# A change to a kernel

A Trainium2 kernel in raw Bass. Each change is traced through the code before it is run; then its result is given, and at the end why.

## The inputs

From the reference program:

~~~python
kernel_name = 'mk_gnn_preln_d2_gnn_r16_6fbc54'
~~~

The reference program's inputs, by name, type and shape:

~~~text
x: float32 [6250, 64]
src: int32 [200000]
dst: int32 [200000]
edge_attr_16: float32 [200000, 16]
L0_gnn_Wl1: float32 [64, 64]
L0_gnn_Wr1: float32 [64, 64]
L0_gnn_a1: float32 [4, 16]
L0_gnn_b1: float32 [64]
L0_gnn_Wl2: float32 [64, 64]
L0_gnn_Wr2: float32 [64, 64]
L0_gnn_a2: float32 [4, 16]
L0_gnn_b2: float32 [64]
L0_gnn_Wl3: float32 [64, 64]
L0_gnn_Wr3: float32 [64, 64]
L0_gnn_a3: float32 [4, 16]
L0_gnn_b3: float32 [64]
L1_gnn_W_edge: float32 [64, 16]
L1_gnn_b_edge: float32 [64]
L1_gnn_W1: float32 [64, 64]
L1_gnn_b1: float32 [64]
L1_gnn_gamma: float32 [64]
L1_gnn_beta: float32 [64]
L1_gnn_W2: float32 [64, 64]
L1_gnn_b2: float32 [64]
~~~

## The kernel

This version passes the check below. Parts that the changes do not touch are left out, as marked.

~~~python
from contextlib import ExitStack
import numpy as np
import concourse.bass as bass
from concourse import mybir
ALU = mybir.AluOpType
ACT = mybir.ActivationFunctionType
AX = mybir.AxisListType
F32 = mybir.dt.float32
BF16 = mybir.dt.bfloat16
F32R = mybir.dt.float32r
I16 = mybir.dt.int16
I32 = mybir.dt.int32
P = 128
N, C, H, O = 6250, 64, 4, 16
E, KE = 200000, 16
LAYERS = 3
G = 16
J = 1568
TURNS = J // G
# ... lines 20 to 29 stand in the diff
GB = 7
GROUPS = B // GB
EC = tuple(n * P for n in FETCHED)
HOT = tuple(GB * n for n in EC)
ECX, HOTX = max(EC), max(HOT)
PARTS = 2
# ... lines 36 to 41 left out
V = H * HO
TW = C + H
# ... lines 44 to 52 left out
def build(nc, t):
    with ExitStack() as ctx:
        def sb(name, shape, dt=F32):
            return ctx.enter_context(nc.sbuf_tensor("sb_" + name, shape, dt))
        def sem(name):
            return ctx.enter_context(nc.semaphore(name))
        def two(name):
            return [sem(f"{name}{k}") for k in range(2)]
        xl_table = nc.dram_tensor("xl_table", (NB, TW), F32, kind="Internal").ap()
        xr_table = nc.dram_tensor("xr_table", (NB, C), F32, kind="Internal").ap()
        marks = nc.dram_tensor("marks", (EP + NB, C), F32, kind="Internal").ap()
# ... lines 64 to 71 stand in the diff
        x = sb("x", [P, B, C])
# ... lines 73 to 90 left out
        XL = hot_f[1][:, 0:B * TW].rearrange("p (b r) -> p b r", b=B)
# ... lines 92 to 96 left out
        at = PARTS * B * TW
        staged, staged_code = [], []
# ... lines 99 to 103 left out
        left = wide[:, at:at + GB * TW]
        at += GB * TW
        attr = wide[:, at:at + 4 * P].rearrange("p (k e) -> p k e", k=2)
        assert at + 4 * P <= 2 * NB + 256
# ... lines 108 to 114 stand in the diff
        wa = sb("wa", [C, LAYERS, C])
# ... lines 116 to 150 left out
        xl = sb("xl", [P, 2, G, TW])
        mark = sb("mark", [P, 2, G, C])
# ... lines 153 to 158 left out
        lr = sb("lr", [P, G, C])
# ... lines 160 to 162 left out
        v_in = sb("v_in", [P, V, G1])
# ... lines 164 to 177 stand in the diff
        v_denom = v_turn[:, C:V, :]
        v_lin = v_in[:, 0:C, :]
# ... lines 180 to 182 left out
        pG = ctx.enter_context(nc.psum_tensor("pG", [P, MOST, 512], F32))
        pT, pP = pG[:, 0:2, :], pG[:, 2:4, :]
        pB = ctx.enter_context(nc.psum_tensor("pB", [P, 1536], F32))
        xr = pB[:, 0:C * G].rearrange("p (c g) -> p c g", g=G)
        at = C * G
# ... lines 188 to 197 left out
        at = V
# ... lines 199 to 228 left out
        s_code, s_hot, s_wide = two("code_in"), two("one_hot_built"), two("one_hot_widened")
        s_hot_out, s_hot_in = two("one_hot_stored"), two("one_hot_in")
        s_pg, s_sel, s_rows = two("pe_gathered"), two("rows_selected"), two("rows_copied")
        s_parts = sem("xl_parts_ready")
        s_part_steps, s_pick, s_mask = sem("dve_part_steps"), sem("dve_pick_steps"), sem("pick_masks_ready")
        s_idx, s_mark, s_xl = two("idx_in"), two("mark_in"), two("xl_gathered")
        s_passed = sem("waits_passed")
        s_xr_carried, s_xr_begun = sem("xr_carried"), sem("xr_begun")
        s_same, s_xrin, s_xr, s_added = sem("same_spread"), sem("xr_row_turned"), sem("xr_scanned"), sem("s_added")
# ... lines 238 to 260 left out
        def chain(eng, signal, base=0):
# ... lines 262 to 265 left out
            def last():
# ... lines 267 to 272 stand in the diff
            sp.dma_start(dst_i, t["dst_edges"]).then_inc(s_dst, 16)
# ... lines 274 to 280 left out
            sp.dma_start(lane_no[:, :], t["lane_no"].partition_broadcast(P)).then_inc(s_const, 16)
            sp.dma_start(w_gat[:, :, 0:C], t["w_left"]).then_inc(s_weights, 16)
            sp.dma_start(w_gat[:, :, TW:WW], t["w_right"]).then_inc(s_weights, 16)
            sp.dma_start(a_all[:, :], t["a_rows"].partition_broadcast(P)).then_inc(s_weights, 16)
            sp.dma_start(pe_src, t["src_pe_places"]).then_inc(s_src, 16)
            sp.dma_start(pe_src_r, t["src_pe_edges"]).then_inc(s_src, 16)
            sp.wait_ge(s_zero, 1)
            zeros = node_rows.rearrange("p b c -> p (b c)")
            with sp.Fori(0, J * C // (B * C)) as i:
                sp.dma_start(marks_runs[:, bass.ds(i * (B * C), B * C)], zeros[:, 0:B * C]).then_inc(s_filled, 16)
            sp.dma_start(b_all[:, :], t["b_rows"].partition_broadcast(P)).then_inc(s_late, 16)
# ... lines 292 to 294 left out
            sp.dma_start(be_all[:, :], t["b_edge"].partition_broadcast(P)).then_inc(s_late, 16)
            sp.dma_start(b2_all[:, :], t["b2"].partition_broadcast(P)).then_inc(s_late, 16)
# ... lines 297 to 300 left out
            for part in range(3):
# ... lines 302 to 310 stand in the diff
                sp.dma_start(idx[:, k, :], t["src_edges"][:, k * G:(k + 1) * G]).then_inc(s_idx[k], 16)
            def load_mark(turn, k):
                sp.dma_start(mark[:, k].rearrange("p g c -> p (g c)"),
# ... lines 314 to 328 stand in the diff
                sp.dma_start(state_runs[:, bass.ds(turn * (G * ROW), G * ROW)],
                             turn_out[:, k].rearrange("p g r -> p (g r)")).then_inc(s_stored[k], 16)
# ... lines 331 to 358 stand in the diff
                    sp.dma_start(mark[:, k].rearrange("p g c -> p (g c)"),
                                 marks_runs[:, k * (G * C):(k + 1) * (G * C)]).then_inc(s_mark[k], 16)
            tables_out(0)
            for k in range(2):
                sp.wait_ge(s_hot[k], 1)
# ... lines 364 to 412 stand in the diff
                sp.dma_start(xl_table.rearrange("(p b) c -> p b c", p=P)[:, sl, :], XL[:, sl, :]).then_inc(s_tab_l, 16)
            for k in range(2):
# ... lines 415 to 424 stand in the diff
            for g in range(GROUPS):
# ... lines 426 to 430 left out
        def _(pool):
# ... lines 432 to 443 left out
            def turn_gathers(use, k, blocks):
                pool.wait_ge(s_used[k], use)
                pool.wait_ge(s_idx[k], (use + 1) * 16)
                pool.sem_inc(s_passed, 1)
                for j in blocks:
                    gather(xl[:, k, j, :], xl_table, idx[:, k, j:j + 1]).then_inc(s_xl[k], 16)
            with pool.Fori(0, LAYERS) as l:
# ... lines 451 to 455 left out
                pool.wait_ge(s_tab_r, (l + 1) * (16 * GROUPS))
# ... lines 457 to 463 stand in the diff
                pool.wait_ge(s_stored[1], (l + 1) * (16 * PAIRS))
# ... lines 465 to 479 left out
        def share(k, q):
            lo, hi = SHARES[k][q]
# ... lines 482 to 487 left out
        def _(pe):
# ... lines 489 to 494 left out
            def pe_gather(copied, q, k, n=TW):
                pe.wait_ge(s_rows[q], copied)
                pe.sem_inc(s_passed, 1)
                if q and n == TW:
                    pe.wait_ge(s_pg[0], copied + 1)
                    pe.sem_inc(s_passed, 1)
                lo, hi, bank = share(k, q)
                for a in range(lo, hi):
                    for m in range(GB):
                        for part in range(PARTS):
                            rows = xl_part[part][:, m * GB * TW:(m + 1) * GB * TW].rearrange("p (b c) -> p b c", b=GB)
                            product = pe.matmul(pG[:, bank + a - lo, 0:GB * n], hot[k][:, m, a * P:(a + 1) * P], rows[:, :, 0:n],
                                                start=(m == 0 and part == 0), stop=(m == GB - 1 and part == PARTS - 1))
                product.then_inc(s_pg[q], 1)
# ... lines 509 to 516 left out
            def attention_layer(l, first):
# ... lines 518 to 533 left out
                if first:
                    pe.wait_ge(s_rank, 1)
                    pe.matmul(pB[:, 512:513], next_lane[:, :], ranks_f[:, 0, B - 1:B], start=True, stop=True).then_inc(s_rank, 1)
                    pe.wait_ge(s_fix_map, 1)
# ... lines 538 to 549 stand in the diff
                pe.transpose(pT[0:V, 0, P:2 * P], fin_m[:].rearrange("p o h -> p (o h)"), ident[:, :]).then_inc(s_finT, 1)
# ... lines 551 to 561 left out
            pe.wait_ge(s_parts, (LAYERS + 1) * GROUPS)
# ... lines 563 to 571 stand in the diff
                    for q in range(2):
                        for half in range(2):
                            rows = slice(half * 64, half * 64 + 64)
# ... lines 575 to 583 stand in the diff
# ... lines 584 to 612 left out
        def _(act):
            def copy(out, in_):
                return act.activation(out, in_, ACT.Copy)
# ... lines 616 to 622 left out
# ... lines 623 to 633 stand in the diff
                act.wait_ge(s_xr, scanned)
                copy(same_c[:, :, 1:G], same[:, bass.ds(turn, 1), 2:G1].to_broadcast([P, C, G - 1])).then_inc(s_same, 1)
            def spread_neg(turn):
# ... lines 637 to 643 stand in the diff
                act.wait_ge(s_pg[q], used)
                act.sem_inc(s_passed, 1)
                lo, hi, bank = share(k, q)
                copy(hot[k][:, :, lo * P:hi * P], staged[k][:, :, lo * P:hi * P]).then_inc(s_wide[q], 1)
            def widen_both(ready, filled, used, k, n=TW):
# ... lines 649 to 665 stand in the diff
            def hand_out_first(first_done, k):
                act.wait_ge(s_first_sums, first_done)
                copy(turn_out[:, k, :, 0:SUMS[2]], s_run[:, 0:SUMS[2], 1:G1].rearrange("p v g -> p g v"))
            def hand_out(all_done, k, lo=0):
                act.wait_ge(s_sums, all_done)
                copy(turn_out[:, k, :, lo:V], s_run[:, lo:V, 1:G1].rearrange("p v g -> p g v")).then_inc(s_out, 1)
            def hand_out_linear(all_done, stored, turn, k):
                act.wait_ge(s_sums, all_done)
                act.wait_ge(s_stored[k], stored)
                rows = turn_out[:, k].rearrange("p g r -> p (g r)")[:, 0:G * C]
                copy(rows.rearrange("p (g c) -> p g c", g=G), lin_run[:, :, 1:G1].rearrange("p c g -> p g c")).then_inc(s_out, 1)
                act.wait_ge(s_out, all_done)
                act.dma_start(agg_runs[:, bass.ds(turn * (G * C), G * C)], rows).then_inc(s_stored[k], 16)
# ... lines 679 to 682 left out
            def sums_carry():
                copy(v_in[:, :, 0:1], s_run[:, :, G:G1])
            def attention_turn(l, i, k, fresh=False, ahead=3):
# ... lines 686 to 691 stand in the diff
                    copy(xr_carry[:, :].unsqueeze(2), xr[:, :, G - 1:G]).then_inc(s_xr_carried, 1)
# ... lines 693 to 700 left out
                else:
                    act.wait_ge(s_xr_carried, l * (TURNS - 1) + turn + 1)
                    act.sem_inc(s_passed, 1)
# ... lines 704 to 718 stand in the diff
                else:
                    sums_carry()
                    hand_out_max(use * 16, k)
# ... lines 722 to 724 left out
            def attention_layer(l, fresh):
                for g in range(GROUPS):
                    act.wait_ge(s_hT, l * GROUPS + (g + 1))
                    copy(hT[:, 0:4, :], pT[0:C, 0, :].rearrange("p (i q) -> p i q", i=4))
                    copy(hT[:, 4:GB, :], pT[0:C, 1, 0:3 * P].rearrange("p (i q) -> p i q", i=3)).then_inc(s_hTc, 1)
                    act.wait_ge(s_pp, l * GROUPS + (g + 1))
                    for lo, both in ((0, pG[:, 2, 0:3 * WW]), (3, pG[:, 3, 0:3 * WW]), (6, pB[:, 0:WW])):
                        both = both.rearrange("p (i q) -> p i q", q=WW)
                        n = both.shape[1]
                        copy(XL[:, g * GB + lo:g * GB + lo + n, :], both[:, :, 0:TW])
                        ins = copy(XR[:, g * GB + lo:g * GB + lo + n, :], both[:, :, TW:WW])
                    ins.then_inc(s_xlxr, 1)
# ... lines 737 to 767 stand in the diff
                    for k in range(2):
                        attention_turn(l, i, k, fresh=fresh)
                for ahead in (3, 2, 1, 0):
# ... lines 771 to 779 left out
            def low_part(g):
                act.wait_ge(s_left, g + 1)
                copy(xl_part[1][:, g * GB * TW:(g + 1) * GB * TW], left).then_inc(s_parts, 1)
            for g in range(GROUPS):
# ... lines 784 to 791 left out
                copy(xl_part[0][:, g * GB * TW:(g + 1) * GB * TW], XL[:, sl, :].rearrange("p b c -> p (b c)")).then_inc(s_high, 1)
            low_part(GROUPS - 1)
            def relu_rows(turn, turn_all):
                act.wait_ge(s_sums, turn_all)
                copy(same_part.rearrange("p (c g) -> p c g", g=G1), same[:, bass.ds(turn, 1), :].to_broadcast([P, LIN_SUMS[1], G1]))
                copy(v_lin[:, :, 0:1], lin_run[:, :, G:G1]).then_inc(s_same, 1)
                act.wait_ge(s_lin, turn + 1)
                act.activation(v_lin[:, :, 1:G1], s[:].rearrange("p g c -> p c g"), ACT.Relu).then_inc(s_lin_relu, 1)
            def linear_turn(i, k, first=False, last=False):
# ... lines 801 to 821 stand in the diff
# ... lines 822 to 833 left out
            for g in range(GROUPS):
                act.wait_ge(s_zT, g + 1)
                copy(zT[:, g * GB * P:(g * GB + 4) * P], pT[0:C, 0, :])
                copy(zT[:, (g * GB + 4) * P:(g + 1) * GB * P], pT[0:C, 1, 0:3 * P]).then_inc(s_zTc, 1)
# ... lines 838 to 852 left out
        def _(dve):
# ... lines 854 to 979 left out
            def build_one_hot(built, k):
                dve.wait_ge(s_code[k], (built + 1) * 16)
                dve.sem_inc(s_passed, 1)
                ts(staged[k].rearrange("p m e -> p (m e)"), staged_code[k], code_no[:, 0:1], None, ALU.is_equal).then_inc(s_hot[k], 1)
            def select_stage(k, q, stage, width=TW):
                lo, hi, bank = share(k, q)
                n = (3, 2, 1)[stage] * width
                at = (4, 2, 1)[stage] * width
                rows = pG[:, bank:bank + hi - lo, :]
                return dve.copy_predicated(rows[:, :, 0:n], over(pick_turn[:, k, stage, lo:hi], n), rows[:, :, at:at + n])
            def select_rows(gathered, masked, selects, k, q, width=TW):
                dve.wait_ge(s_mask, masked)
                dve.sem_inc(s_passed, 1)
                dve.wait_ge(s_pg[q], gathered)
                dve.sem_inc(s_passed, 1)
                select_stage(k, q, 0, width).then_inc(s_pick, 1)
                dve.wait_ge(s_pick, selects * 2 + 1)
                dve.sem_inc(s_passed, 1)
                select_stage(k, q, 1, width).then_inc(s_pick, 1)
                dve.wait_ge(s_pick, selects * 2 + 2)
                dve.sem_inc(s_passed, 1)
                select_stage(k, q, 2, width).then_inc(s_sel[q], 1)
            def cut_parts(g, base):
                done, last, steps = chain(dve, s_part_steps, base + g * 2)
                src = XL[:, g * GB:(g + 1) * GB, :].rearrange("p b c -> p (b c)")
# ... lines 1005 to 1008 left out
            def begin_xr(turn_all, turn, k, carried):
                dve.wait_ge(s_xrin, turn_all + 1)
# ... lines 1011 to 1022 left out
            def linear_sums(turn_all):
                dve.wait_ge(s_out, turn_all)
                for lo, hi in zip(LIN_SUMS[:-2], LIN_SUMS[1:-1]):
                    scan_sums(same_part, lo, hi)
                scan_sums(same_part, LIN_SUMS[-2], LIN_SUMS[-1]).then_inc(s_sums, 1)
            def attention_turn(l, i, k, last=False, build=False):
# ... lines 1029 to 1039 stand in the diff
                e_turn = e_in[:, 0, :, 1:G1]
                done(red(e_turn.rearrange("p h g -> p g h"), lr[:].rearrange("p g (h o) -> p g h o", h=H), AX.X, ALU.add)); steps_done()
                done(tt(e_turn, e_turn, xl[:, k, :, C:TW].rearrange("p g h -> p h g"), ALU.add)); steps_done()
# ... lines 1043 to 1049 left out
                if last:
# ... lines 1051 to 1053 left out
                    dve.wait_ge(s_used[k], use + 1)
# ... lines 1055 to 1058 left out
                    scan_sums(f_flat, SUMS[1], SUMS[2]).then_inc(s_first_sums, 1)
# ... lines 1060 to 1069 stand in the diff
                    dve.wait_ge(s_v, turn_all)
                    tt(v_g[:].rearrange("p g (h o) -> p g h o", h=H), xl_heads, weights, ALU.mult).then_inc(s_used[k], 1)
                    dve.wait_ge(s_pick, picks + 1)
                    dve.sem_inc(s_passed, 1)
                    select_stage(1 - k, 0, 1).then_inc(s_pick, 1)
                    begin_xr(turn_all + 1, bass.ds(turn + 1, 1), 1 - k, l * (TURNS - 1) + turn + 1)
                    dve.wait_ge(s_pick, picks + 2)
# ... lines 1077 to 1085 stand in the diff
                    dve.wait_ge(s_v, turn_all + 1)
                    dve.wait_ge(s_out, turn_all)
                    scan_sums(f_flat, SUMS[0], SUMS[1])
                    dve.wait_ge(s_pick, picks + 3)
# ... lines 1090 to 1092 left out
                    dve.wait_ge(s_pick, picks + 4)
# ... lines 1094 to 1098 left out
            def attention_layer(l, build, nodes=True):
                for g in range(GROUPS):
                    dve.wait_ge(s_xlxr, l * GROUPS + (g + 1))
                    cut_parts(g, l * (2 * GROUPS))
# ... lines 1103 to 1118 stand in the diff
                attention_turn(l, PAIRS - 2, 0, build=build)
# ... lines 1120 to 1131 left out
            def fix_group(l, g, n=V):
# ... lines 1133 to 1137 left out
                dve.copy_predicated(node_rows[:, sl, 0:n], over(fix_mask[:, sl].bitcast(I32), n), pF[:, :, 0:n]).then_inc(s_fixed, 1)
# ... lines 1139 to 1168 left out
            def node_groups(l):
                cp(row_p, b_all[:, bass.ds(l * C, C)])
                done, last, steps = chain(dve, s_node, l * K_NODE)
                for g in range(GROUPS):
# ... lines 1173 to 1180 left out
                    ts(h[:, sl, :], h[:, sl, :], floor_all[:, bass.ds(l, 1)], None, ALU.max).then_inc(s_h, 1)
# ... lines 1182 to 1193 left out
            def left_part(g):
                dve.wait_ge(s_high, g + 1)
                dve.wait_ge(s_parts, LAYERS * GROUPS + g)
                src = XL[:, g * GB:(g + 1) * GB, :].rearrange("p b c -> p (b c)")
                tt(left, src, xl_part[0][:, g * GB * TW:(g + 1) * GB * TW].bitcast(F32), ALU.subtract).then_inc(s_left, 1)
# ... lines 1199 to 1226 left out
            left_part(GROUPS - 1)
# ... lines 1228 to 1243 stand in the diff
                dve.sem_inc(s_used[k], 1)
# ... lines 1245 to 1306 left out
def kernel(**inputs):
# ... lines 1308 to 1313 left out
    src = np.zeros(EP, np.int32)
# ... lines 1315 to 1318 left out
    dst[-1] = N + 1
# ... lines 1320 to 1325 stand in the diff
        "dst_edges": dst[1:1 + EP].reshape(P, J),
        "dst_before": dst[0:EP].reshape(P, J),
        "dst_next_run": dst[1 + J::J].reshape(P, 1),
# ... lines 1329 to 1337 left out
# ... lines 1338 to 1345 stand in the diff
        "run_no": (np.arange(P, dtype=np.float32) * J).reshape(P, 1),
        "lane_no": np.arange(P, dtype=np.float32),
# ... lines 1348 to 1354 left out
~~~

## The check

Each version is built for the chip and then run in the instruction-level simulator with its race detector on. The run must end, and the outputs must be finite and agree with the reference within bounds. A version can fail by a data race, a semaphore race, a deadlock, NaN or inf, wrong values, a read of memory that it has not written, or a refusal by the build. The simulator fills memory that was never written with NaN and refuses most reads of bytes that still belong to an earlier tile. The race detector takes semaphore waits and drains, with what follows from them, as order. Queue order serves between TensorE's matmuls and transposes, except in the row-tile case below; on another engine it does not order a compute instruction's write after an earlier compute instruction's read, whatever the distance. It also counts as data races, when nothing orders them, two engines on one PSUM bank and 32-partition quadrant, reads included; two matmuls from different row tiles of one tiling mode into one bank and quadrant; and two Pool instructions in which different Q7 cores both read or both write the same 16 partitions, the cores being counted from each operand's start partition. A wait on an engine's compute instruction covers its earlier compute instructions. Most reads of SBUF or PSUM bytes last written under another tensor's name are refused, padding included.

## Change 1, to the kernel above

~~~diff
--- before.py
+++ after.py
@@ -20,10 +20,13 @@
 PAIRS = TURNS // 2
 FETCHED = (4, 5)
 PAIR = sum(FETCHED)
+STEPS = TURNS + 2
+STEP_PAIRS = PAIRS + 1
 MOST = max(FETCHED)
 SHARES = tuple(((0, n - 2), (n - 2, n)) for n in FETCHED)
 SHARE_BANK = (0, MOST - 2)
 GD = tuple(G - n for n in FETCHED)
+AHEAD_AT = tuple(GD[0] - PAIR + k * FETCHED[0] for k in range(2))
 EP = P * J
 B = 49
 NB = P * B
@@ -64,8 +67,8 @@
         state_rows = nc.dram_tensor("state_rows", (EP + 1, ROW), F32, kind="Internal").ap()
         agg_rows = nc.dram_tensor("agg_rows", (EP + 1, C), F32, kind="Internal").ap()
         splitters = nc.dram_tensor("splitters", (SROWS,), I32, kind="Internal").ap()
-        codes = nc.dram_tensor("codes", (TURNS, HOTX), I16, kind="Internal").ap()
-        hots = nc.dram_tensor("hots", (TURNS, P, HOTX), BF16, kind="Internal").ap()
+        codes = nc.dram_tensor("codes", (STEPS, HOTX), I16, kind="Internal").ap()
+        hots = nc.dram_tensor("hots", (STEPS, P, HOTX), BF16, kind="Internal").ap()
         marks_runs = marks[0:EP, :].rearrange("(p j) c -> p (j c)", p=P)
         state_runs = state_rows[0:EP, :].rearrange("(p j) c -> p (j c)", p=P)
         agg_runs = agg_rows[0:EP, :].rearrange("(p j) c -> p (j c)", p=P)
@@ -108,7 +111,7 @@
         ident = sb("ident", [P, P])
         node_no = sb("node_no", [P, B])
         code_no = sb("code_no", [P, 1])
-        pick = sb("pick", [P, 3, PAIRS * PAIR])
+        pick = sb("pick", [P, 3, STEP_PAIRS * PAIR])
         pick_turn = sb("pick_turn", [P, 2, 3, MOST], I32)
         run_no = sb("run_no", [P, 1])
         w_gat = sb("w_gat", [C, LAYERS, WW])
@@ -164,14 +167,14 @@
         v_g = sb("v_g", [P, G, C])
         s_run = sb("s_run", [P, V, G1])
         turn_out = sb("turn_out", [P, 2, G, ROW])
-        pe_src = s[0:TURNS].rearrange("p g c -> p (g c)")[:, 0:ECX].bitcast(I32)
-        pe_tmp = lr[0:TURNS].rearrange("p g c -> p (g c)")[:, 0:ECX]
+        pe_src = s[0:STEPS].rearrange("p g c -> p (g c)")[:, 0:ECX].bitcast(I32)
+        pe_tmp = lr[0:STEPS].rearrange("p g c -> p (g c)")[:, 0:ECX]
         out_flat = turn_out[:].rearrange("p k g r -> p (k g r)")
-        src_r = out_flat[:, 0:3 * PAIRS * PAIR].rearrange("p (a n) -> p a n", a=3)
-        pe_codes = [xl[0:TURNS, 1].rearrange("p g c -> p (g c)")[:, 0:3 * ECX // 2].bitcast(I16),
-                    v_g[0:TURNS].rearrange("p g c -> p (g c)")[:, 0:3 * ECX // 2].bitcast(I16),
-                    out_flat[0:TURNS, 3 * PAIRS * PAIR + 1:3 * PAIRS * PAIR + 1 + ECX // 2].bitcast(I16)]
-        pe_src_r = v_in[:].rearrange("p v g -> p (v g)")[:, 0:PAIRS * PAIR].bitcast(I32)
+        src_r = out_flat[:, 0:3 * STEP_PAIRS * PAIR].rearrange("p (a n) -> p a n", a=3)
+        pe_codes = [xl[0:STEPS, 1].rearrange("p g c -> p (g c)")[:, 0:3 * ECX // 2].bitcast(I16),
+                    v_g[0:STEPS].rearrange("p g c -> p (g c)")[:, 0:3 * ECX // 2].bitcast(I16),
+                    out_flat[0:STEPS, 3 * STEP_PAIRS * PAIR:3 * STEP_PAIRS * PAIR + ECX // 2].bitcast(I16)]
+        pe_src_r = v_in[:].rearrange("p v g -> p (v g)")[:, 0:STEP_PAIRS * PAIR].bitcast(I32)
         src_r_flat = src_r[:, 0, :]
         v_turn = v_in[:, :, 1:G1]
         v_heads = v_turn[:, 0:C, :].rearrange("p (o h) g -> p g h o", h=H)
@@ -267,6 +270,9 @@
                 eng.wait_ge(signal, base + count[0])
             return done, last, count
         K_TURN, K_ENDS, K_NODE = 5, 10, 4 * GROUPS
+        LAYER_ROWS = tuple(16 * (PAIRS * GD[k] - (PAIR, 0)[k]) for k in range(2))
+        def rows_of(l, before, k):
+            return l * LAYER_ROWS[k] + before * (16 * GD[k]) + 16 * (AHEAD_AT[0], GD[1])[k]
         block = ctx.enter_context(nc.Block())
         @block.sync
         def _(sp):
@@ -302,9 +308,9 @@
                 sp.dma_start(codes[:, 3 * part * ECX:min(3 * part + 3, GB) * ECX], pe_codes[part]).then_inc(s_code_out, 16)
             sp.wait_ge(s_code_out, 48)
             sp.wait_ge(s_index, 1)
-            def code_row(turn, k):
+            def code_row(step, k):
                 sp.dma_start(staged_code[k].rearrange("p (m e) -> p m e", m=GB),
-                             codes[bass.ds(turn, 1), :].rearrange("a (m e) -> (a m) e", m=GB)[:, ECX - EC[k]:ECX].partition_broadcast(P)
+                             codes[bass.ds(step, 1), :].rearrange("a (m e) -> (a m) e", m=GB)[:, ECX - EC[k]:ECX].partition_broadcast(P)
                              ).then_inc(s_code[k], 16)
             for k in range(2):
                 code_row(k, k)
@@ -314,15 +320,15 @@
                              marks_runs[:, bass.ds(turn * (G * C), G * C)]).then_inc(s_mark[k], 16)
             def load_attr(turn, k):
                 sp.dma_start(attr[:, k, :], t["attr_t"][bass.ds(turn, 1)].rearrange("a p q -> (a p) q")).then_inc(s_attr[k], 16)
-            def next_idx(gathered, turn, k):
-                sp.wait_ge(s_xl[k], gathered * (16 * GD[k]))
+            def next_idx(l, before, turn, k):
+                sp.wait_ge(s_xl[k], rows_of(l, before, k))
                 sp.sem_inc(s_passed, 1)
                 load_idx(turn, k)
             def load_idx(turn, k):
                 sp.dma_start(idx[:, k, :], t["src_edges"][:, bass.ds(turn * G, G)]).then_inc(s_idx[k], 16)
-            def load_hot(turn, k):
+            def load_hot(step, k):
                 sp.dma_start(staged[k].rearrange("p m e -> p (m e)"),
-                             hots[bass.ds(turn, 1)].rearrange("a p e -> (a p) e")[:, 0:HOT[k]]).then_inc(s_hot_in[k], 16)
+                             hots[bass.ds(step, 1)].rearrange("a p e -> (a p) e")[:, 0:HOT[k]]).then_inc(s_hot_in[k], 16)
             def store_turn(turn_all, turn, k):
                 sp.wait_ge(s_out, turn_all + 1)
                 sp.sem_inc(s_passed, 1)
@@ -331,28 +337,29 @@
             def next_mark(turn_all, ahead, k):
                 sp.wait_ge(s_xr, turn_all + 1)
                 load_mark(ahead, k)
-            def next_hot(turn_all, ahead, k):
-                sp.wait_ge(s_wide[1], turn_all + 2)
+            def next_hot(widened, ahead, k):
+                sp.wait_ge(s_wide[1], widened)
                 sp.sem_inc(s_passed, 1)
                 load_hot(ahead, k)
-            def fresh_hot(built, turn, k):
+            def fresh_hot(built, step, k):
                 sp.wait_ge(s_hot[k], built)
                 sp.sem_inc(s_passed, 1)
-                store_hot(turn, k)
-            def store_hot(turn, k):
-                sp.dma_start(hots[bass.ds(turn, 1)].rearrange("a p e -> (a p) e")[:, 0:HOT[k]], staged[k].rearrange("p m e -> p (m e)")).then_inc(s_hot_out[k], 16)
-            def load_code(stored, widened, turn, k):
+                store_hot(step, k)
+            def store_hot(step, k):
+                sp.dma_start(hots[bass.ds(step, 1)].rearrange("a p e -> (a p) e")[:, 0:HOT[k]], staged[k].rearrange("p m e -> p (m e)")).then_inc(s_hot_out[k], 16)
+            def load_code(stored, widened, step, k):
                 sp.wait_ge(s_hot_out[k], stored * 16)
                 sp.sem_inc(s_passed, 1)
                 sp.wait_ge(s_wide[1], widened)
                 sp.sem_inc(s_passed, 1)
-                code_row(turn, k)
+                code_row(step, k)
             def tables_out(l):
                 for g in range(GROUPS):
                     sl = slice(g * GB, (g + 1) * GB)
                     sp.wait_ge(s_xlxr, l * GROUPS + (g + 1))
                     sp.dma_start(xl_table.rearrange("(p b) c -> p b c", p=P)[:, sl, :], XL[:, sl, :]).then_inc(s_tab_l, 16)
                     sp.dma_start(xr_table.rearrange("(p b) c -> p b c", p=P)[:, sl, :], XR[:, sl, :]).then_inc(s_tab_r, 16)
+            def first_marks(l):
                 sp.wait_ge(s_marked, (l + 1) * (16 * B))
                 sp.sem_inc(s_passed, 1)
                 for k in range(2):
@@ -364,49 +371,56 @@
                 store_hot(k, k)
             for k in range(2):
                 load_code(1, 1 + k, 2 + k, k)
-            fresh_hot(2, 2, 0)
-            next_idx(1, 2, 0)
+            for k in range(2):
+                fresh_hot(2, 2 + k, k)
+                load_code(2, 3 + k, 4 + k, k)
+            fresh_hot(3, 4, 0)
+            first_marks(0)
+            next_idx(0, 0, 2, 0)
             with sp.Fori(0, PAIRS - 3) as i:
                 for k in range(2):
                     next_mark(2 * i + k, 2 * i + (2 + k), k)
-                    fresh_hot(i + (k + 2), 2 * i + (3 + k), 1 - k)
-                    load_code(i + 2, 2 * i + (3 + k), 2 * i + (4 + k), k)
-                    next_idx(i + (1 + k), 2 * i + (3 + k), 1 - k)
+                    fresh_hot(i + (k + 3), 2 * i + (5 + k), 1 - k)
+                    load_code(i + 3, 2 * i + (5 + k), 2 * i + (6 + k), k)
+                    next_idx(0, i + k, 2 * i + (3 + k), 1 - k)
                     store_turn(2 * i + k, 2 * i + k, k)
             for turn in range(TURNS - 6, TURNS):
                 if turn + 2 < TURNS:
                     next_mark(turn, turn + 2, turn % 2)
                 if turn + 3 < TURNS:
-                    fresh_hot((turn + 3) // 2 + 1, turn + 3, (turn + 3) % 2)
+                    fresh_hot((turn + 5) // 2 + 1, turn + 5, (turn + 5) % 2)
                 if turn + 4 < TURNS:
-                    load_code((turn + 4) // 2, turn + 3, turn + 4, turn % 2)
+                    load_code((turn + 6) // 2, turn + 5, turn + 6, turn % 2)
                 if turn + 1 < TURNS:
-                    next_idx((turn + 1) // 2 + 1, (turn + 3) % TURNS, (turn + 1) % 2)
+                    next_idx(0, (turn + 1) // 2, (turn + 3) % TURNS, (turn + 1) % 2)
                 store_turn(turn, turn, turn % 2)
             sp.wait_ge(s_local, 16)
             for k in range(2):
-                sp.wait_ge(s_hot_out[k], 16 * PAIRS)
-                sp.wait_ge(s_wide[1], TURNS - 1 + k)
+                sp.wait_ge(s_hot_out[k], 16 * STEP_PAIRS)
+                sp.wait_ge(s_wide[1], STEPS - 1 + k)
                 load_hot(k, k)
             with sp.Fori(1, LAYERS) as l:
                 tables_out(l)
-                sp.wait_ge(s_wide[1], l * TURNS + 1)
-                sp.sem_inc(s_passed, 1)
-                load_hot(2, 0)
-                next_idx(l * PAIRS + 1, 2, 0)
+                for step in range(2, 5):
+                    next_hot(l * STEPS + (step - 1), step, step % 2)
+                first_marks(l)
+                next_idx(l, 0, 2, 0)
                 with sp.Fori(0, PAIRS - 2) as i:
                     for k in range(2):
                         next_mark(l * TURNS + 2 * i + k, 2 * i + (2 + k), k)
-                        next_hot(l * TURNS + 2 * i + k, 2 * i + (3 + k), 1 - k)
-                        next_idx(l * PAIRS + i + (1 + k), 2 * i + (3 + k), 1 - k)
+                        next_hot(l * STEPS + 2 * i + (k + 4), 2 * i + (5 + k), 1 - k)
+                        next_idx(l, i + k, 2 * i + (3 + k), 1 - k)
                         store_turn(l * TURNS + 2 * i + k, 2 * i + k, k)
                 for turn in range(TURNS - 4, TURNS):
                     if turn + 2 < TURNS:
                         next_mark(l * TURNS + turn, turn + 2, turn % 2)
                     if turn + 1 < TURNS:
-                        next_hot(l * TURNS + turn, (turn + 3) % TURNS, (turn + 1) % 2)
-                        next_idx(l * PAIRS + ((turn + 1) // 2 + 1), (turn + 3) % TURNS, (turn + 1) % 2)
+                        if turn + 3 < TURNS:
+                            next_hot(l * STEPS + (turn + 4), turn + 5, (turn + 1) % 2)
+                        next_idx(l, (turn + 1) // 2, (turn + 3) % TURNS, (turn + 1) % 2)
                     store_turn(l * TURNS + turn, turn, turn % 2)
+                for k in range(2):
+                    next_hot(l * STEPS + (STEPS - 1 + k), l * 2 + (k - 2), k)
             for g in range(GROUPS):
                 sl = slice(g * GB, (g + 1) * GB)
                 sp.wait_ge(s_gin, g + 1)
@@ -415,10 +429,10 @@
                 sp.dma_start(attr[:, k, :], t["attr_t"][k]).then_inc(s_attr[k], 16)
             with sp.Fori(0, PAIRS - 1) as i:
                 for k in range(2):
-                    sp.wait_ge(s_xl[k], (i + (LAYERS * PAIRS + 1)) * (16 * GD[k]))
+                    sp.wait_ge(s_xl[k], (i + 1) * (16 * GD[k]) + LAYERS * LAYER_ROWS[k])
                     load_idx(2 * i + (2 + k), k)
-                    sp.wait_ge(s_wide[1], 2 * i + (LAYERS * TURNS + k + 1))
-                    load_hot(2 * i + (2 + k), k)
+                    sp.wait_ge(s_wide[1], 2 * i + (LAYERS * STEPS + k + 1))
+                    load_hot(2 * i + (4 + k), k)
                     sp.wait_ge(s_ea[k], i + 1)
                     load_attr(2 * i + (2 + k), k)
             result = t["out"].rearrange("(p b) c -> p b c", p=P)
@@ -457,7 +471,9 @@
                 pool.wait_ge(s_tab_l, (l + 1) * (16 * GROUPS))
                 pool.sem_inc(s_passed, 1)
                 gather(xr_first[:, :], xr_table, run_first[:, 0:1]).then_inc(s_xr_first, 16)
-                with pool.Fori(0, PAIRS) as i:
+                turn_gathers(l * PAIRS, 0, range(AHEAD_AT[0]))
+                turn_gathers(l * PAIRS, 1, range(GD[1]))
+                with pool.Fori(1, PAIRS) as i:
                     for k in range(2):
                         turn_gathers(l * PAIRS + i, k, range(GD[k]))
                 pool.wait_ge(s_stored[0], (l + 1) * (16 * PAIRS))
@@ -538,12 +554,12 @@
                     pe.matmul(pB[:, 576:576 + B], fix_part[:, :], fix_block[:, :], start=True, stop=True).then_inc(s_fix_map, 1)
                 pe.wait_ge(s_parts, (l + 1) * GROUPS)
                 pe.sem_inc(s_passed, 1)
-                with pe.Fori(0, PAIRS) as i:
+                with pe.Fori(0, STEP_PAIRS) as i:
                     for k in range(2):
                         for q in range(2):
-                            pe.wait_ge(s_wide[q], l * TURNS + 2 * i + (k + 1))
+                            pe.wait_ge(s_wide[q], l * STEPS + 2 * i + (k + 1))
                             pe.sem_inc(s_passed, 1)
-                            pe_gather(l * TURNS + 2 * i + k, q, k)
+                            pe_gather(l * STEPS + 2 * i + k, q, k)
                 pe.wait_ge(s_fin, l + 1)
                 pe.sem_inc(s_passed, 1)
                 pe.transpose(pT[0:V, 0, 0:P], fin_s[:, :], ident[:, :])
@@ -563,9 +579,9 @@
             pe.sem_inc(s_passed, 1)
             with pe.Fori(0, PAIRS) as i:
                 for k in range(2):
-                    pe.wait_ge(s_wide[0], 2 * i + (LAYERS * TURNS + k + 1))
+                    pe.wait_ge(s_wide[0], 2 * i + (LAYERS * STEPS + k + 1))
                     pe.sem_inc(s_passed, 1)
-                    pe_gather(2 * i + (LAYERS * TURNS + k), 0, k, C)
+                    pe_gather(2 * i + (LAYERS * STEPS + k), 0, k, C)
                     pe.wait_ge(s_attr[k], (i + 1) * 16)
                     pe.wait_ge(s_ea_used, 2 * i + k)
                     pe.sem_inc(s_passed, 1)
@@ -575,9 +591,9 @@
                             product = pe.matmul(pE[:, half * 512 + q * 256:half * 512 + q * 256 + 256], attr[rows, k, q * P:(q + 1) * P],
                                                 w_blk[rows, half * 256:half * 256 + 256], start=True, stop=True)
                     product.then_inc(s_ea[k], 1)
-                    pe.wait_ge(s_wide[1], 2 * i + (LAYERS * TURNS + k + 1))
+                    pe.wait_ge(s_wide[1], 2 * i + (LAYERS * STEPS + k + 1))
                     pe.sem_inc(s_passed, 1)
-                    pe_gather(2 * i + (LAYERS * TURNS + k), 1, k, C)
+                    pe_gather(2 * i + (LAYERS * STEPS + k), 1, k, C)
             pe.wait_ge(s_fin, LAYERS + 1)
             pe.transpose(pT[0:C, 0, 0:P], fin_s[:, 0:C], ident[:, :]).then_inc(s_finT, 1)
             pe.wait_ge(s_rsc, LAYERS + 1)
@@ -623,11 +639,12 @@
             act.dma_start(split_all, splitters.partition_broadcast(P)).then_inc(s_split_in, 16)
             act.wait_ge(s_std, 1)
             act.activation(stat[:, 2, :], stat[:, 1, :], ACT.Sqrt).then_inc(s_std, 1)
-            def rows_copied(selected, used, q, k, n=TW):
+            def rows_copied(selected, used, q, k, n=TW, ahead=False):
                 act.wait_ge(s_sel[q], selected)
                 act.wait_ge(s_used[k], used)
                 lo, hi, bank = share(k, q)
-                copy(xl[:, k, GD[k] + lo:GD[k] + hi, 0:n], pG[:, bank:bank + hi - lo, 0:n]).then_inc(s_rows[q], 1)
+                buf, at = (0, AHEAD_AT[k]) if ahead else (k, GD[k])
+                copy(xl[:, buf, at + lo:at + hi, 0:n], pG[:, bank:bank + hi - lo, 0:n]).then_inc(s_rows[q], 1)
             def turn_masks(i, k):
                 copy(pick_turn[:, k, :, 0:FETCHED[k]], pick[:, :, bass.ds(i * PAIR + k * FETCHED[0], FETCHED[k])]).then_inc(s_mask, 1)
             def spread_same(scanned, turn):
@@ -637,7 +654,7 @@
                 act.activation(neg_h[:, :, :], same[:, bass.ds(turn, 1), :].to_broadcast([P, H, G1]), ACT.Identity, bias=neg_col[:, 0:1], scale=-NEG).then_inc(s_e_carried, 1)
             def turn_marks(marked, k):
                 act.wait_ge(s_mark[k], marked)
-                copy(xr[:, :, 1:G], mark[:, k, 1:G, :].rearrange("p g c -> p c g")).then_inc(s_xrin, 1)
+                copy(xr[:, :, 1:G].rearrange("p c g -> p g c"), mark[:, k, 1:G, :]).then_inc(s_xrin, 1)
             def widen(ready, filled, used, k, q, n=TW):
                 act.wait_ge(ready[k], filled)
                 act.sem_inc(s_passed, 1)
@@ -649,17 +666,17 @@
                 for q in range(2):
                     widen(ready, filled, used, k, q, n)
             def widen_first(l, i, k, fresh):
-                used = l * TURNS + 2 * i + (k + 2)
+                used = l * STEPS + 2 * i + (k + 4)
                 if fresh:
-                    widen(s_hot, i + (k + 2), used, 1 - k, 0)
+                    widen(s_hot, i + (k + 3), used, 1 - k, 0)
                 else:
-                    widen(s_hot_in, (l * PAIRS + i) * 16 - (PAIRS - 2 - k) * 16, used, 1 - k, 0)
+                    widen(s_hot_in, (l * STEP_PAIRS + i) * 16 - (STEP_PAIRS - 3 - k) * 16, used, 1 - k, 0)
             def widen_second(l, i, k, fresh):
-                used = l * TURNS + 2 * i + (k + 1)
+                used = l * STEPS + 2 * i + (k + 3)
                 if fresh:
-                    widen(s_hot, i + 2, used, k, 1)
+                    widen(s_hot, i + 3, used, k, 1)
                 else:
-                    widen(s_hot_in, (l * PAIRS + i) * 16 - (PAIRS - 2) * 16, used, k, 1)
+                    widen(s_hot_in, (l * STEP_PAIRS + i) * 16 - (STEP_PAIRS - 3) * 16, used, k, 1)
             def hand_out_max(stored, k):
                 act.wait_ge(s_stored[k], stored)
                 copy(turn_out[:, k, :, V:ROW], m_run[:, k, :, 1:G1].rearrange("p h g -> p g h"))
@@ -686,6 +703,7 @@
                 use = l * PAIRS + i
                 turn = 2 * i + k
                 turn_all = l * TURNS + 2 * i + k
+                selected = l * STEPS + 2 * i + (k + 4)
                 last = ahead == 0
                 if not last:
                     act.wait_ge(s_added, turn_all + 1)
@@ -704,15 +722,15 @@
                     turn_marks((use + k + 1) * 16, 1 - k)
                     act.wait_ge(s_used[k], use + 1)
                     sums_factors().then_inc(s_f, 1)
-                    rows_copied(turn_all + 2, use + k, 0, 1 - k)
+                    rows_copied(selected, use + k, 0, 1 - k)
                     copy(v_turn[:, 0:C, :].rearrange("p c g -> p g c"), v_g[:].rearrange("p g (h o) -> p g o h", h=H)).then_inc(s_v, 1)
                     copy(e_in[:, 0, :, 0:1], m_run[:, k, :, G:G1])
                     spread_neg(turn + 1)
                     if ahead >= 2:
                         widen_second(l, i, k, fresh)
                         spread_same(turn_all + 2, turn + 2)
-                        turn_masks(i + 1, k)
-                    rows_copied(turn_all + 2, use + k, 1, 1 - k)
+                        turn_masks(i + 2, k)
+                    rows_copied(selected, use + k, 1, 1 - k)
                 act.wait_ge(s_sums, turn_all + 1)
                 if last:
                     hand_out(turn_all + 1, k, SUMS[2])
@@ -737,31 +755,35 @@
                 act.wait_ge(s_masks, 1)
                 spread_same(l * TURNS, 0)
                 spread_neg(0)
-                turn_masks(0, 0)
+                for k in range(2):
+                    turn_masks(0, k)
+                def widen_step(step, q):
+                    if fresh:
+                        widen(s_hot, step // 2 + 1, max(step - 1, 0), step % 2, q)
+                    else:
+                        widen(s_hot_in, (l - 1) * (STEP_PAIRS * 16) + (step // 2 + 1) * 16, l * STEPS + max(step - 1, 0), step % 2, q)
                 if fresh:
                     act.wait_ge(s_filled, 16 * (2 + J // B))
-                    widen_both(s_hot, 1, 0, 0)
-                else:
-                    widen_both(s_hot_in, (l - 1) * (PAIRS * 16) + 16, l * TURNS, 0)
+                for q in range(2):
+                    widen_step(0, q)
                 act.wait_ge(s_parts, (l + 1) * GROUPS)
                 act.sem_inc(s_passed, 1)
                 act.wait_ge(s_tab_l, (l + 1) * (16 * GROUPS))
                 act.sem_inc(s_passed, 1)
-                if fresh:
-                    widen_both(s_hot, 1, 0, 1)
-                else:
-                    widen_both(s_hot_in, (l - 1) * (PAIRS * 16) + 16, l * TURNS, 1)
                 for q in range(2):
-                    rows_copied(l * TURNS + 1, l * PAIRS, q, 0)
+                    widen_step(1, q)
+                for step in range(3):
+                    for q in range(2):
+                        rows_copied(l * STEPS + (step + 1), l * PAIRS, q, step % 2, ahead=step < 2)
+                    if step < 2:
+                        turn_masks(1, step)
+                        for q in range(2):
+                            widen_step(step + 2, q)
                 act.wait_ge(s_start, l + 1)
                 act.sem_inc(s_passed, 1)
                 turn_marks((l * PAIRS + 1) * 16, 0)
                 spread_same(l * TURNS + 1, 1)
-                turn_masks(0, 1)
-                if fresh:
-                    widen(s_hot, 2, 1, 0, 0)
-                else:
-                    widen(s_hot_in, (l - 1) * (PAIRS * 16) + 32, l * TURNS + 1, 0, 0)
+                widen_step(4, 0)
                 if fresh:
                     act.activation(rf[0:1, 0:1], stat[0:1, 0, 0:1], ACT.Exp)
                 with act.Fori(0, PAIRS - 2) as i:
@@ -801,21 +823,22 @@
                 use = i + LAYERS * PAIRS
                 turn = 2 * i + k
                 turn_all = 2 * i + (k + LAYERS * TURNS)
+                step_all = 2 * i + (k + LAYERS * STEPS)
                 if not first:
                     relu_rows(turn - 1, turn_all - 1)
                     if not last:
-                        widen_both(s_hot_in, (i + k) * 16 + ((LAYERS - 1) * PAIRS + 1) * 16, turn_all, 1 - k, C)
-                rows_copied(turn_all + 1, use, 0, k, C)
+                        widen_both(s_hot_in, (i + k) * 16 + ((LAYERS - 1) * STEP_PAIRS + 1) * 16, step_all, 1 - k, C)
+                rows_copied(step_all + 1, use, 0, k, C)
                 if not last:
-                    turn_masks(i + k, 1 - k)
+                    turn_masks(i + (k + 1), 1 - k)
                 if not first:
                     hand_out_linear(turn_all, (use + k - 1) * 16, turn - 1, 1 - k)
-                rows_copied(turn_all + 1, use, 1, k, C)
-            turn_masks(0, 0)
-            widen_both(s_hot_in, (LAYERS - 1) * (PAIRS * 16) + 16, LAYERS * TURNS, 0, C)
+                rows_copied(step_all + 1, use, 1, k, C)
+            turn_masks(1, 0)
+            widen_both(s_hot_in, (LAYERS - 1) * (STEP_PAIRS * 16) + 16, LAYERS * STEPS, 0, C)
             act.wait_ge(s_parts, (LAYERS + 1) * GROUPS)
             act.wait_ge(s_tab_l, 16 * GROUPS * (LAYERS + 1))
-            widen_both(s_hot_in, (LAYERS - 1) * (PAIRS * 16) + 16, LAYERS * TURNS, 1, C)
+            widen_both(s_hot_in, (LAYERS - 1) * (STEP_PAIRS * 16) + 16, LAYERS * STEPS, 1, C)
             linear_turn(0, 0, first=True)
             linear_turn(0, 1)
             with act.Fori(1, PAIRS - 1) as i:
@@ -1029,11 +1052,12 @@
                 use = l * PAIRS + i
                 turn = 2 * i + k
                 turn_all = l * TURNS + 2 * i + k
+                step_all = l * STEPS + 2 * i + (k + 2)
                 done, steps_done, steps = chain(dve, s_turn, turn_all * K_TURN)
                 dve.wait_ge(s_xr, turn_all + 1)
                 for q in range(2):
-                    dve.wait_ge(s_rows[q], turn_all + 1)
-                dve.wait_ge(s_xl[k], (use + 1) * (16 * GD[k]))
+                    dve.wait_ge(s_rows[q], step_all + 1)
+                dve.wait_ge(s_xl[k], rows_of(l, i, k))
                 tt(s[:], xl[:, k, :, 0:C], xr.rearrange("p c g -> p g c"), ALU.add).then_inc(s_added, 1)
                 dve.wait_ge(s_added, turn_all + 1)
                 done(dve.scalar_tensor_tensor(out=lr[:], in0=s[:], scalar=0.0, in1=blocks(a_turn, G), op0=ALU.max, op1=ALU.mult)); steps_done()
@@ -1060,10 +1084,10 @@
                     scan_sums(f_flat, SUMS[2], SUMS[3])
                     scan_sums(f_flat, SUMS[3], SUMS[4]).then_inc(s_sums, 1)
                 else:
-                    picks = (turn_all + 1) * 4
-                    dve.wait_ge(s_mask, turn_all + 2)
+                    picks = (step_all + 1) * 4
+                    dve.wait_ge(s_mask, step_all + 2)
                     dve.sem_inc(s_passed, 1)
-                    dve.wait_ge(s_pg[0], turn_all + 2)
+                    dve.wait_ge(s_pg[0], step_all + 2)
                     dve.sem_inc(s_passed, 1)
                     select_stage(1 - k, 0, 0).then_inc(s_pick, 1)
                     dve.wait_ge(s_w, turn_all + 1)
@@ -1077,9 +1101,9 @@
                     dve.sem_inc(s_passed, 1)
                     select_stage(1 - k, 0, 2).then_inc(s_sel[0], 1)
                     if build:
-                        build_one_hot(i + (1 + k), 1 - k)
+                        build_one_hot(i + (2 + k), 1 - k)
                     scan_xr(turn_all + 1)
-                    dve.wait_ge(s_pg[1], turn_all + 2)
+                    dve.wait_ge(s_pg[1], step_all + 2)
                     dve.sem_inc(s_passed, 1)
                     select_stage(1 - k, 1, 0).then_inc(s_pick, 1)
                     dve.wait_ge(s_f, turn_all + 1)
@@ -1103,16 +1127,17 @@
                 ts(a_turn, a_all[:, bass.ds(l * C, C)], 1.0 - SLOPE, None, ALU.mult)
                 dve.memset(e_in[:, 0, :, 0:1], NEG)
                 dve.memset(v_in[:, :, 0:1], 0.0)
-                for q in range(2):
-                    select_rows(l * TURNS + 1, l * TURNS + 1, l * (2 * TURNS) + q, 0, q)
+                for step in range(3):
+                    for q in range(2):
+                        select_rows(l * STEPS + (step + 1), l * STEPS + (step + 1), l * (2 * STEPS) + (2 * step + q), step % 2, q)
+                    if build:
+                        build_one_hot(1 + step // 2, step % 2)
                 dve.wait_ge(s_xr_first, (l + 1) * 16)
                 cp(xr_carry[:, :], xr_first[:, :]).then_inc(s_start, 1)
                 dve.wait_ge(s_start, l + 1)
                 dve.sem_inc(s_passed, 1)
                 begin_xr(l * TURNS, slice(0, 1), 0, None)
                 scan_xr(l * TURNS)
-                if build:
-                    build_one_hot(1, 0)
                 with dve.Fori(0, PAIRS - 2) as i:
                     for k in range(2):
                         attention_turn(l, i, k, build=build)
@@ -1228,16 +1253,17 @@
             def linear_turn(i, k, first=False):
                 turn = 2 * i + k
                 turn_all = 2 * i + (k + LAYERS * TURNS)
-                selects = 4 * i + (2 * k + 2 * LAYERS * TURNS)
+                step_all = 2 * i + (k + LAYERS * STEPS)
+                selects = 4 * i + (2 * k + 2 * LAYERS * STEPS)
                 if not first:
                     dve.wait_ge(s_lin_relu, turn)
                     dve.wait_ge(s_same, turn_all)
                     linear_sums(2 * i + (LAYERS * TURNS + k - 1))
-                select_rows(turn_all + 1, turn_all + 1, selects, k, 0, C)
-                select_rows(turn_all + 1, turn_all + 1, selects + 1, k, 1, C)
-                dve.wait_ge(s_rows[0], turn_all + 1)
-                dve.wait_ge(s_rows[1], turn_all + 1)
-                dve.wait_ge(s_xl[k], (i + (LAYERS * PAIRS + 1)) * (16 * GD[k]))
+                select_rows(step_all + 1, step_all + 1, selects, k, 0, C)
+                select_rows(step_all + 1, step_all + 1, selects + 1, k, 1, C)
+                dve.wait_ge(s_rows[0], step_all + 1)
+                dve.wait_ge(s_rows[1], step_all + 1)
+                dve.wait_ge(s_xl[k], (i + 1) * (16 * GD[k]) + LAYERS * LAYER_ROWS[k])
                 dve.wait_ge(s_ea[k], i + 1)
                 tt(s[:], xl[:, k, :, 0:C], pE.rearrange("p (g c) -> p g c", g=G), ALU.add).then_inc(s_lin, 1)
                 dve.wait_ge(s_lin, turn + 1)
@@ -1320,6 +1346,9 @@
     attr = np.zeros((EP, KE), np.float32)
     attr[:E] = arr["edge_attr_16"]
     attr_t = attr.reshape(P, TURNS, 2, 2, 4, KE).transpose(1, 2, 4, 5, 3, 0).reshape(TURNS, P, 2 * P)
+    by_turn = src.reshape(P, TURNS, G)
+    ahead = [by_turn[:, 0:1, AHEAD_AT[k] + FETCHED[k] - MOST:AHEAD_AT[k] + FETCHED[k]] for k in range(2)]
+    by_step = np.concatenate(ahead + [by_turn[:, :, G - MOST:]], axis=1)
     data = {
         "x_nodes": x_nodes,
         "src_edges": src.reshape(P, J),
@@ -1338,8 +1367,8 @@
         "channel_cols": np.stack([arr["L1_gnn_b1"], arr["L1_gnn_gamma"], arr["L1_gnn_beta"]], axis=1),
         "b_edge": arr["L1_gnn_b_edge"],
         "b2": arr["L1_gnn_b2"],
-        "src_pe_places": src.reshape(P, TURNS, G)[:, :, G - MOST:].transpose(1, 2, 0).reshape(TURNS, ECX),
-        "src_pe_edges": np.concatenate([src.reshape(P, TURNS, G)[:, k::2, GD[k]:] for k in range(2)], axis=2).reshape(P, PAIRS * PAIR),
+        "src_pe_places": by_step.transpose(1, 2, 0).reshape(STEPS, ECX),
+        "src_pe_edges": np.concatenate([by_step[:, k::2, MOST - FETCHED[k]:] for k in range(2)], axis=2).reshape(P, STEP_PAIRS * PAIR),
         "code_no": (np.arange(P, dtype=np.float32) * GB).reshape(P, 1),
         "identity": np.eye(P, dtype=np.float32),
         "node_no": np.arange(NB, dtype=np.float32).reshape(P, B),
~~~

### Trace

1. The diff in order.
 - Constants: STEPS=100, STEP_PAIRS=50, AHEAD_AT=(3,7); G=16, FETCHED=(4,5), GD=(12,11).
 - `codes`/`hots` get 100 rows; `pick` goes from 441 to 450 columns. The setup views of `s`, `lr`, `xl`, `v_g`, `turn_out`, `v_in` go from 98 to 100 partitions or from 441 to 450 columns.
 - `rows_of` gives new `s_xl` counts.
 - SP: `first_marks` is split out of `tables_out`; hot stores and loads run two steps further ahead.
 - Pool: turn 0 gathers 3 columns instead of 12.
 - PE: 100 steps per layer.
 - ACT: `rows_copied(ahead=)`, masks, widening, and a transposed view in `turn_marks`.
 - DVE: three selects and three builds in the prologue; counts use STEPS.
 - Host: `by_step` prefixes two steps taken from turn 0.

2. Setup views. `ECX`=640. `xl[:,1]` holds 16·68=1088 floats against 960 needed, and `v_g` holds 1024. `out_flat` (ROW=72 follows from V=68 plus four heads) holds 2304, against 1350+320=1670, and the third code part starts at 1350, just past `src_r`. `v_in` holds 68·17=1156 against 450. `pick` grows 108 bytes. The arithmetic filling these views is left out; it goes through the renamed extents where visible. All fit.

3. Host layout. Step 0 takes columns 2:7 of turn 0, and its last four are 3..6. Step 1 takes 7:12. `code_row` takes `ECX - EC[k]:ECX`, so it gets exactly those. `src_pe_edges` gives each pair 4 then 5 columns; `turn_masks` reads `i * PAIR + k * FETCHED[0]`. Turn t>0's fetched columns become step t+2. Turn 0 is covered by 0..2 gathered, 3..6 step 0, 7..11 step 1, 12..15 step 2, with no gap and no overlap.

4. `s_xl`. Parity 0 per layer: 3+48·12=579 gathers, and LAYER_ROWS[0]=16·(588-9)=16·579. Parity 1: 539. `rows_of(l,0,0)` adds 48; `before`=1 adds 240=16·15. SP's `next_idx(0, i + k, …, 1 - k)` names turn 2i+1 for k=0 and 2i+2 for k=1, right both times. In the linear turns, `(i + 1) * (16 * GD[k]) + LAYERS * LAYER_ROWS[k]` assumes full gathers; that pool loop is left out and unchanged. The next parity-0 gathers wait for `s_used[0]`, so no early increment fills a wait.

5. `s_rows`/`s_sel`/`s_pg` counts. The prologue makes 3 and turns 0..96 make 97, so 100 per layer. Attention turn t has step_all = lS+t+2. The read of `xl` waits `s_rows` ≥ lS+t+3, which is steps 0..t+2. The select for step t+3 waits `s_pg` ≥ lS+t+4. ACT's `selected` is lS+t+4. `s_pick`: 12+97·4=400=4·STEPS, and `picks`=(lS+t+3)·4 matches 12+4t. Linear: `selects` starts at 600, doubled to 1200. Exact.

6. Masks. Two at the layer start, two in the prologue, then turns 0..95 (ahead ≥ 2) make 96, total 100. Turn t writes step t+4 into `pick_turn[k]`; the last is pair 49. Could it overwrite a mask still in use? Step t+2's last select was waited for by `rows_copied(…, 1, …)` in turn t-1. In the prologue `turn_masks(1, 0)` follows both copies of step 0. Linear starts with `turn_masks(1, 0)` (step 2) and continues with pair i+k+1, giving steps 2i+3 and 2i+4. No mask is lost.

7. Widening. `hot[n%2]` for step n needs step n-2 gathered, `s_pg` ≥ lS+n-1. `widen_step` uses `max(step - 1, 0)`; `widen_first` is n=t+5 with used lS+t+4; `widen_second` is n=t+4 with lS+t+3. The prologue does steps 0..3 fully and 4 for q=0, so turn 0 continues with 4 (q=1) and 5 (q=0). The end is n=99 for both. `s_hot_in` at l=1, i=0, k=0: (50-47)·16=48, the third load of parity 1, step 5. Right.

8. SP in layer 0. `load_code(2, 3, 4, 0)` needs step 2 stored and widened; ACT widens step 2 after copying step 0, needing the DVE build after its step-0 selects. Is there a circle with `build_one_hot(2, 0)`? It waits `s_code[0]` ≥ 48, which that load supplies; the load needs only the earlier build and widening. `load_code(2, 4, 5, 1)` needs step 3 widened, after step 1 copied and `build_one_hot(1, 1)`. `fresh_hot(3, 4, 0)` then opens the way to `first_marks(0)`; ACT asks for marks only after `s_start`, which DVE gives without marks. No circle.

9. Steady state. DVE at turn t builds step t+5 after the code loaded in SP's iteration t-1, which waited for `s_wide[1]` ≥ t+4, meaning step t+3 in the same `staged` buffer is widened, and for its store. At i=45,k=1 (t=91) this is step 96. Tail: stores 97, 98, 99 at turns 92..94, codes 98, 99 at 92, 93; stored counts 49 and 49. `16 * STEP_PAIRS` is then met.

10. Later layers. `next_hot` loads 2,3,4, then 5..98 for turns 0..93, and 99 at turn 94; the guard `turn + 3 < TURNS` stops there. The reload `l * 2 + (k - 2)` gives 0,1 after layer 1 and 2,3 after layer 2, which are the linear steps. Linear first waits 101·16: loads are 1+50+50=101. Its further loads `2 * i + (4 + k)` end at row 99. In bounds.

11. New writes to `xl[:, 0, 3:12]` by ACT. Step 1 waits `s_used[1]` although it writes buffer 0. Does anything cover buffer 0? Step 0's copy, earlier on ACT, waited `s_used[0]` ≥ l·PAIRS, whose DVE reader had waited the old gathers. Pool's new gathers write columns 0..2 only. DVE waits `s_rows` for all three steps. The copy is PSUM to SBUF fp32 on ScalarE, a legal path.

12. PSUM. Step n+1's matmul into share q waits for the copy of step n in share q; q=0 uses banks 0..2 and q=1 uses 3..4, so DVE selects on the other share meet no bank. That matters because the Trainium skill's PSUM page makes any two engines on one bank and quadrant a collision. `turn_marks` only reorders both access patterns alike in `pB`.

13. XL aliases `hot_f[1]`. `widen_step(1, q)` still follows the `s_parts` and `s_tab_l` waits. XR's place is left out; the buffers now written before `s_marked` (`hot`, `staged`) were already holding steps 0 and 1 by then. `mark` loads still follow `s_marked`, and `tables_out` before them follows the previous layer.

14. Weighing: every printed count balances and no wait closes on itself. The riskiest new access is ACT's step-1 copy into buffer 0, closed by `act.wait_ge(s_used[k], used)` in the preceding step-0 copy. The remaining risk sits in unprinted setup lines. The forecast is a pass.

Verdict before the run: it passes the check (chance of passing: 83 in 100).

### Result

The version passed the check.

## Why change 1 passed

A near version deadlocked:

~~~text
DeadlockException: Deadlock detected!
simulate(): machine quiescent with 8 timeline(s) still parked — deadlock:
  Core 0: ACT waits for SP, SP waits for DVE, DVE waits for ACT.
  The program has branches, so an instruction said to be still to come may never run.
  Core 0: ACT is stuck at I-2834 (Activation, kernel.py:631): mark_in0 (Sem161) is 0 and must be >= 16. SP I-160 (DMACopy, kernel.py:366) would add 16, but comes 3 instructions after I-156, where SP is stuck; 6 more instructions would add to it.
[cut]
~~~

From that version to this one:

~~~diff
--- before.py
+++ after.py
@@ -1131,6 +1131,6 @@
                     for q in range(2):
                         select_rows(l * STEPS + (step + 1), l * STEPS + (step + 1), l * (2 * STEPS) + (2 * step + q), step % 2, q)
-                    if build and step < 2:
-                        build_one_hot(1, step)
+                    if build:
+                        build_one_hot(1 + step // 2, step % 2)
                 dve.wait_ge(s_xr_first, (l + 1) * 16)
                 cp(xr_carry[:, :], xr_first[:, :]).then_inc(s_start, 1)
@@ -1139,6 +1139,4 @@
                 begin_xr(l * TURNS, slice(0, 1), 0, None)
                 scan_xr(l * TURNS)
-                if build:
-                    build_one_hot(2, 0)
                 with dve.Fori(0, PAIRS - 2) as i:
                     for k in range(2):
~~~

The weak place is the order in layer 0's prologue. SP runs `fresh_hot(3, 4, 0)`, which waits for `s_hot[0]` ≥ 3, before `first_marks(0)` loads the first marks. The third build of parity 0 must therefore finish without any marks. `build_one_hot(1 + step // 2, step % 2)` inside DVE's loop does this: at step 2 it calls `build_one_hot(2, 0)`, ahead of `begin_xr`. Its own wait, `s_code[0]` ≥ 48, is met by `load_code(2, 3, 4, 0)`, which needs step 2 stored and widened but no marks.

The near version left that build after `begin_xr` and `scan_xr`. `begin_xr` opens with `dve.wait_ge(s_xrin, turn_all + 1)`, and ACT raises `s_xrin` in `turn_marks`, after waiting for `s_mark[0]` ≥ 16. The message shows ACT at that wait, with mark_in0 at 0, and SP stuck at I-156, three instructions before the mark load I-160. It cuts off the other waits, so I-156 is likely the `s_hot[0]` wait and DVE's wait likely `s_xrin`. The ring ACT, SP, DVE, ACT agrees. The deciding rule comes from the code: no wait may depend on an instruction queued behind a wait that depends on it.

On a chip. No chip run of this version is shown, and a pass in the simulator leaves that open.

The trace in hindsight. The forecast was right. Step 8 decided it: it asked whether `build_one_hot(2, 0)` closes a circle, followed its `s_code[0]` ≥ 48 to `load_code(2, 3, 4, 0)`, and put `fresh_hot(3, 4, 0)` ahead of `first_marks(0)`. It did not say outright that the build must precede `begin_xr`, which is the near version's fault. Step 2 rested on left-out setup arithmetic, step 4 on the left-out pool loop for the linear turns, step 7's end of `widen_first` on a left-out guard, and step 13 on the unseen place of `XR`. The pass settles these for the simulator only.

To carry over. When a prologue is deepened so that one queue waits for an extra product before loading data, check that the producer makes that product before its own first wait that depends on the data.
